# A change to a kernel

A Trainium2 kernel in raw Bass. Each change is traced through the code before it is run; then its result is given, and at the end why.

## The inputs

From the reference program:

~~~python
kernel_name = 'mk_xattn_seq_d2_seqx_r4_65af5c'
~~~

The reference program's inputs, by name, type and shape:

~~~text
x: float32 [4, 1024, 256]
ctx_1024: float32 [4, 154, 256]
L0_xattn_Wq1: float32 [256, 256]
L0_xattn_Wkv1: float32 [256, 512]
L0_xattn_Wo1: float32 [256, 256]
L0_xattn_bo1: float32 [256]
L0_xattn_Wq2: float32 [256, 256]
L0_xattn_Wkv2: float32 [256, 512]
L0_xattn_Wo2: float32 [256, 256]
L0_xattn_bo2: float32 [256]
L0_xattn_Wff1: float32 [256, 2048]
L0_xattn_bff1: float32 [2048]
L0_xattn_Wff2: float32 [1024, 256]
L0_xattn_bff2: float32 [256]
L0_xattn_ln1_s: float32 [256]
L0_xattn_ln1_b: float32 [256]
L0_xattn_ln2_s: float32 [256]
L0_xattn_ln2_b: float32 [256]
L0_xattn_ln3_s: float32 [256]
L0_xattn_ln3_b: float32 [256]
L1_xattn_Wq: float32 [256, 256]
L1_xattn_bq: float32 [256]
L1_xattn_Wk: float32 [256, 256]
L1_xattn_bk: float32 [256]
L1_xattn_Wv: float32 [256, 256]
L1_xattn_bv: float32 [256]
~~~

## The kernel

This version passes the check below. Parts that the changes do not touch are left out, as marked.

~~~python
from contextlib import ExitStack
import concourse.bass as bass
from concourse import mybir
F32 = mybir.dt.float32
BF16 = mybir.dt.bfloat16
F32R = mybir.dt.float32r
ALU = mybir.AluOpType
ACT = mybir.ActivationFunctionType
AX_X = mybir.AxisListType.X
P = 128
B, S, D = 4, 1024, 256
H, DH = 16, 16
KD = D // P
CTX = 154
CT = CTX // 2
NCT = B * 2
CH = 256
TT = CH // P
NCH = B * S // CH
G = 4
W = P // G
VW = DH + 1
HG = H // G
CPB = S // CH
NU = NCH * HG
KT = S // P
SLOTS = HG * KT
PAIRS = G * TT
FF = 4 * D
FM = FF // P
PR2 = 5
# ... lines 32 to 34 left out
PART_AT = ((0, 1, 2), (2, 1, 0))
STACK = ((0, 1, 0), (1, 2, 2))
ROWS = 6 * DH
# ... lines 38 to 51 stand in the diff
def max_tiles(place):
# ... lines 53 to 61 stand in the diff
    ctx = ExitStack()
    with ctx:
# ... lines 64 to 67 left out
        def sem(name):
            return ctx.enter_context(nc.semaphore(name))
# ... lines 70 to 80 left out
        wq1 = sb("wq1", [P, KD, D])
        wkv1 = sb("wkv1", [P, KD, 2 * D])
# ... lines 83 to 94 left out
        bff1 = cols[:, 0:2 * FM]
# ... lines 96 to 110 left out
        pre_x = sb("pre_x", [P, TT, D])
# ... lines 112 to 115 left out
        pre_yT = sb("pre_yT", [P, KD, CH])
        qk_parts = [sb(f"qk_parts{i}", [P, 3, KD * CH], BF16) for i in range(2)]
        qk_f = [sb(f"qk_f{i}", [P, KD * CH]) for i in range(2)]
# ... lines 119 to 130 left out
        q2st_full = sb("q2st", [P, H, CH], BF16)
        q2st = q2st_full[0:ROWS + SHIFT, :, :]
        k2st = sb("k2st", [ROWS + SHIFT, H, CTX], BF16)
# ... lines 134 to 138 left out
        mx2 = sb("mx2", [P, H, TT])
        sh2_hi = sb("sh2_hi", [H * TT, P], BF16)
        sh2_lo = sb("sh2_lo", [H * TT, P], BF16)
        probs2_full = sb("probs2", [P, PR2, 2 * CH])
        probs2 = probs2_full[0:CT, :, :]
# ... lines 144 to 146 left out
        hT = sb("hT", [P, FM, CH])
# ... lines 148 to 179 left out
        ps_max = [ps(f"ps_max{i}", [P, 512]) for i in range(2)]
        ps_s = [ps(f"ps_s{i}", [P, 512]) for i in range(2)]
        ps_o = ps("ps_o", [P, 512])
# ... lines 183 to 191 stand in the diff
        s_const = sem("setup_constants")
# ... lines 193 to 223 left out
        a_T = sem("pre_turned")
        a_y = sem("pre_y")
        a_p = [sem("pre_q"), sem("pre_k")]
        a_f = [sem("pre_q_copied"), sem("pre_k_copied")]
        a_hi = [sem("pre_q_hi"), sem("pre_k_hi")]
        a_rest = [sem("pre_q_rest"), sem("pre_k_rest")]
        a_mid = [sem("pre_q_mid"), sem("pre_k_mid")]
# ... lines 231 to 237 stand in the diff
        g_mt = sem("att_max_tile")
# ... lines 239 to 252 left out
        c_xb = [sem(f"{c}_x_bias") for c in ("mid", "last", "last_end")]
        c_den = [sem(f"{c}_den_loaded") for c in ("mid", "last")]
        c_rd = [sem(f"{c}_inv_den") for c in ("mid", "last")]
        c_inv = [sem(f"{c}_inv_stored") for c in ("mid", "last")]
        c_on = [sem(f"{c}_o_normed") for c in ("mid", "last")]
        c_wo = [sem(f"{c}_wo") for c in ("mid", "last")]
        c_x = [sem(f"{c}_x") for c in ("mid", "last", "last_end")]
        c_st = [sem(f"{c}_stats") for c in ("mid", "last")]
        c_mv = [sem(f"{c}_mean_var") for c in ("mid", "last")]
        c_ve = [sem(f"{c}_var_eps") for c in ("mid", "last")]
        c_rs = [sem(f"{c}_rstd") for c in ("mid", "last")]
        c_xn = [sem(f"{c}_normalised") for c in ("mid", "last")]
        c_T = [sem(f"{c}_turned") for c in ("mid", "last", "last_end")]
        c_y = [sem(f"{c}_y") for c in ("mid", "last", "last_end")]
# ... lines 267 to 269 left out
        c_q2f = sem("mid_q2_copied")
# ... lines 271 to 277 left out
        c_mx = sem("cross_max")
# ... lines 279 to 283 left out
        c_e = sem("cross_exp")
        c_av = sem("cross_pv")
        c_o = sem("cross_o_copied")
# ... lines 287 to 292 left out
        c_h = sem("last_hidden")
# ... lines 294 to 304 left out
        Q2F = 6
        def q2_heads(f):
            h0 = 3 * (f % Q2F)
            return f // Q2F, h0, min(3, H - h0)
# ... lines 309 to 337 stand in the diff
        block = ctx.enter_context(nc.Block())
        @block.sync
        def _(sp):
# ... lines 341 to 348 left out
            at = 0
# ... lines 350 to 369 left out
            def context():
# ... lines 371 to 379 left out
                for i in range(2):
                    span = slice(i * B * CTX // 2, (i + 1) * B * CTX // 2)
                    sp.dma_start(m_s[D:D + 1, span], m_bias[i]).then_inc(s_store, 16)
                sp.wait_ge(s_v2c, NCT)
                sp.dma_start(v2_s.rearrange("(c p) n -> p c n", p=CT), v2_all).then_inc(s_store, 16)
                sp.wait_ge(s_vpb, NCT)
                sp.dma_start(vp_s.rearrange("(c p) n -> p c n", p=CT), vp_all).then_inc(s_store, 16)
                sp.wait_ge(s_store, 9 * 16)
# ... lines 388 to 405 stand in the diff
                yield
            def load_stack(unit):
# ... lines 408 to 414 stand in the diff
                    sp.dma_start(kst[0:3 * DH, heads, :], parts_s[1].rearrange(
                        "(b a j x) k s -> b a k x j s", b=B, a=2, j=G)[b, a, k]).then_inc(g_stack[g], 16)
# ... lines 417 to 449 left out
            def mid(o):
# ... lines 451 to 454 left out
                for i in range(2):
                    sp.wait_ge(g_ost[i], (o + 1) * HG // 2 * 16)
# ... lines 457 to 461 left out
                store_inv(0, rows)
# ... lines 463 to 470 stand in the diff
                yield
            def load_cross(o):
                b = o // (S // CH)
                sp.wait_ge(c_s, o * H)
                sp.wait_ge(c_q2st, (o + 1) * 16)
                q2, k2 = [x.rearrange("x (e k) s -> x e (k s)", k=KD) for x in (q2st, k2st[:, :, :])]
                sp.dma_start(q2[0:3 * DH, :, :], q2_s.rearrange("(o e x) k s -> o x e (k s)", o=NCH, e=H // KD)[o]
                             ).then_inc(c_q2stack, 16)
                sp.dma_start(k2[0:3 * DH, :, :], k2_s.rearrange("(e x) b n -> b x e n", e=H // KD)[b]
                             ).then_inc(c_kv, 16)
                for i in range(3):
                    rows = slice((3 + i) * DH, (4 + i) * DH)
                    sp.dma_start(q2[rows, :, :], q2_s.rearrange(
                        "(o e d t) k s -> o t d e (k s)", o=NCH, e=H // KD, t=3)[o, STACK[0][i]]
                                 ).then_inc(c_q2stack, 16)
                    sp.dma_start(k2[rows, :, :], k2_s.rearrange(
                        "(e d t) b n -> b t d e n", e=H // KD, t=3)[b, STACK[1][i]]).then_inc(c_kv, 16)
# ... lines 488 to 504 stand in the diff
                sp.wait_ge(c_o, o * 4 + 2 * e + 2)
                sp.dma_start(o2_s.rearrange("(o e g p) s -> o e p g s", e=2, g=2, p=P)[o, e],
                             o2_sb[:, e, :].rearrange("p (g s) -> p g s", g=2)).then_inc(c_ost, 16)
            def last(o):
# ... lines 509 to 515 left out
                sp.dma_start(m3[:, :, :], m_s[0:D, :].rearrange("(k p) (b n) -> b p k n", p=P, b=B)[b]).then_inc(c_o2, 16)
                sp.wait_ge(c_av3, o)
                sp.dma_start(vp[:, :, :], vp_s.rearrange("(b a p) n -> b p a n", b=B, p=CT)[b]).then_inc(c_o2, 16)
                yield
                sp.wait_ge(c_rd[1], o + 1)
                store_inv(1, rows)
# ... lines 522 to 529 stand in the diff
                yield
            def store_o(unit):
                sp.wait_ge(g_o, unit + 1)
                sp.dma_start(o1_s[unit * P:(unit + 1) * P, :], o_sb[:, unit % 2, :]).then_inc(g_ost[unit % 2], 16)
# ... lines 534 to 541 stand in the diff
                        heads = slice(unit % HG * G, (unit % HG + 1) * G)
                        for row_, part in ((ROWS, sh_hi), (ROWS + 1, sh_lo)):
                            sp.dma_start(qst[row_:row_ + 1, heads, :].rearrange("a j (q p) -> a (j q) p", p=P),
                                         part[:, :]).then_inc(g_shl, 16)
                def att_work(slot, place):
                    done = first + slot // KT - 1
# ... lines 548 to 562 stand in the diff
                load_values(0, g)
            context()
            run(body, range(MAX_LAG, NIT))
            sp.wait_ge(c_outst, NCH * 16)
        @block.gpsimd
        def _(pool):
# ... lines 569 to 602 left out
            def parts(x, part, at, copied, hi_ready, rest_ready, mid_ready, lo_ready, count):
                hi, mid, lo = [part[:, i, :] for i in at]
                pool.wait_ge(hi_ready, count)
                pool.wait_ge(copied, count)
                nc.gpsimd.tensor_tensor(x[:, :], x[:, :], hi, ALU.subtract).then_inc(rest_ready, 1)
                pool.wait_ge(rest_ready, count)
                nc.gpsimd.tensor_copy(mid, x[:, :]).then_inc(mid_ready, 1)
# ... lines 610 to 660 stand in the diff
        @block.scalar
        def _(act):
            act.wait_ge(s_colT, 1)
            nc.scalar.copy(cols[:, :], ps_o[:, 0:2 * FM + 8 * KD]).then_inc(s_cols, 1)
            act.wait_ge(s_cols, 1)
            act.wait_ge(s_const, 6)
            def context():
# ... lines 668 to 676 left out
                for f in range(4):
                    k, span = f // 2, slice((f % 2) * half, (f % 2 + 1) * half)
# ... lines 679 to 685 left out
                for g in range(2 * KD + 2):
                    k, span = g // 2, slice((g % 2) * half, (g % 2 + 1) * half)
# ... lines 688 to 699 left out
                for i in range(KD * FF1_PIECES):
                    nc.scalar.copy(*ff1_piece(wff1[0], i)).then_inc(s_ffhi, 1)
            def affine(dst, src, layer, done):
                for k in range(KD):
# ... lines 704 to 756 stand in the diff
                        nc.scalar.copy(o2_sb[:, g // 2, (g % 2) * CH:(g % 2 + 1) * CH],
# ... lines 758 to 773 stand in the diff
                                         bias=b_tanh[:, m:m + 1]).then_inc(c_th, 1)
# ... lines 775 to 785 stand in the diff
                    nc.scalar.activation(p3[:, i, :], ps_last[:, i * CH:i * CH + CTX], ACT.Exp,
                                         bias=nm3[:, i:i + 1], accum_out=sum3[:, i:i + 1]).then_inc(c_e3, 1)
# ... lines 788 to 795 stand in the diff
                def exp_tile(step, pair):
# ... lines 797 to 799 left out
                    nc.scalar.activation(probs[:, step % 2, 2 * pair:2 * pair + 2, :].rearrange("p j q -> p (j q)"),
                                         ps_s[pair][:, :], ACT.Exp, scale=SCALE).then_inc(g_e, 1)
# ... lines 802 to 805 left out
                def att_work(slot, place):
# ... lines 807 to 812 left out
                    if slot % KT == 0 and slot and place == SUB - 1:
                        o_copy(step // KT - 1)
# ... lines 815 to 821 stand in the diff
        @block.vector
        def _(dve):
            def context():
                for tile in (kst, k2st):
                    nc.vector.memset(tile[ROWS:ROWS + SHIFT, :, :], 1.0).then_inc(s_ones, 1)
# ... lines 827 to 847 left out
            def normalise(dst, x, mean_var, rstd_, done):
                for i in range(TT):
# ... lines 850 to 863 stand in the diff
            def norm_o(which, sums, invs):
# ... lines 865 to 867 left out
            def residual(which, dst, bank, x, o):
                dve.wait_ge(c_xb[which], o + 1)
                nc.vector.tensor_tensor(dst[:, :, :].rearrange("p i d -> p (i d)"), bank[:, :],
# ... lines 871 to 883 stand in the diff
                residual(0, x1[o % 2], ps_pre, x0, o)
                stats(x1[o % 2], st[0], mv[0], c_st[0], c_mv[0], o * 2)
# ... lines 886 to 914 stand in the diff
                stats(x2, st[1], mv[1], c_st[1], c_mv[1], o * 2)
# ... lines 916 to 923 left out
                for m in range(FM):
                    dve.wait_ge(c_th, o * FM + m + 1)
                    dve.wait_ge(c_gb, o * FM + m + 1)
# ... lines 927 to 940 stand in the diff
                                        AX_X, ALU.max).then_inc(c_mx3, 1)
                dve.wait_ge(c_mx3, o + 1)
                nc.vector.tensor_scalar(nm3[:, :], mx3[:, :], -1.0, None, ALU.mult).then_inc(c_nm3, 1)
                yield
# ... lines 945 to 957 stand in the diff
                dve.wait_ge(hi_done, count)
# ... lines 959 to 966 stand in the diff
                        negative(ps_max[0][0:PAIRS, 0:P], sh_hi, sh_lo, g_shi, g_slo, unit)
                    if not 0 <= unit < NU:
                        return
                    for i in range(max_tiles(place - 1), max_tiles(place)):
                        dve.wait_ge(g_mt, unit * 2 * PAIRS + i + 1)
                        nc.vector.tensor_reduce(mxh[:, i // 2, i % 2:i % 2 + 1], ps_max[i % 2][:, :], AX_X,
                                                ALU.max).then_inc(g_mx, 1)
                    if place == MAX_PAIRED:
# ... lines 975 to 981 stand in the diff
        @block.tensor
        def _(pe):
            mm = nc.tensor.matmul
            pe.wait_ge(s_load, N_FIRST * 16)
            pe.wait_ge(s_const, 2)
            nc.tensor.transpose(ps_o[:, 0:2 * FM + 8 * KD], cols_n, ident[0:2 * FM + 8 * KD, 0:2 * FM + 8 * KD]
                                ).then_inc(s_colT, 1)
# ... lines 989 to 994 stand in the diff
                    for k in range(KD):
                        last = nc.tensor.transpose(ps_w[c % 3][:, k * P:k * P + CT], ctx_n[:, c, k * P:(k + 1) * P],
# ... lines 997 to 1007 left out
                for f in range(4):
                    m, span = f // 2, slice((f % 2) * half, (f % 2 + 1) * half)
# ... lines 1010 to 1044 left out
            def turn(bank, x):
                for k in range(KD):
                    for i in range(TT):
                        last = nc.tensor.transpose(bank[:, k * CH + i * P:k * CH + (i + 1) * P],
                                                   x[:, i, k * P:(k + 1) * P], ident[:, :])
                return last
            def project(bank, w, y):
                for m in range(KD):
                    for k in range(KD):
                        last = mm(bank[:, m * CH:(m + 1) * CH], w[:, k, m * P:(m + 1) * P], y[:, k, :],
                                  start=(k == 0), stop=(k == KD - 1))
                return last
            def project_rows(bank, y, w):
                for i in range(TT):
                    for k in range(KD):
                        last = mm(bank[:, i * D:(i + 1) * D], y[:, k, i * P:(i + 1) * P], w[:, k, :],
# ... lines 1061 to 1143 stand in the diff
                                last = mm(ps_cross[j * W:j * W + VW, 0:CH],
                                          v2[:, a, i * VW:(i + 1) * VW], probs2[:, i % PR2, a * CH:(a + 1) * CH],
                                          start=(a == 0), stop=(a == 1), tile_position=(0, j * W))
# ... lines 1147 to 1173 stand in the diff
                    yield
                pe.wait_ge(c_h, (o + 1) * FM)
                for q in range(4):
                    i = q // 2
                    for m in range((q % 2) * FM // 2, (q % 2 + 1) * FM // 2):
                        last = mm(ps_last[:, i * D:(i + 1) * D], hT[:, m, i * P:(i + 1) * P], wff2[:, m, :],
                                  start=(m == 0), stop=(m == FM - 1))
# ... lines 1181 to 1187 stand in the diff
                pe.wait_ge(c_y[2], o + 1)
                for i in range(TT):
# ... lines 1190 to 1192 left out
# ... lines 1193 to 1199 stand in the diff
                        last = nc.tensor.transpose(ps_last[0:CT, a * CH + i * P:a * CH + (i + 1) * P],
# ... lines 1201 to 1204 left out
                for i in range(TT):
                    for a in range(2):
                        last = mm(ps_last[:, i * D:(i + 1) * D], p3T[:, a, i * P:(i + 1) * P], vp[:, a, :],
# ... lines 1208 to 1218 stand in the diff
                    if not 0 <= unit < NU:
                        return
                    c, g = divmod(unit, HG)
                    for i in range(max_tiles(place - 1), max_tiles(place)):
                        h, q, k = g * G + i // 2 // TT, i // 2 % TT, i % 2
                        if i == 0:
                            pe.wait_ge(g_stack[g], (c + 1 + c // CPB + 1) * 64)
                            pe.wait_ge(g_slo, unit)
                        pe.wait_ge(g_mx, unit * 2 * PAIRS + max(0, i - 1))
                        mm(ps_max[i % 2][:, :], qst[0:ROWS, h, q * P:(q + 1) * P],
                           kst[0:ROWS, h, k * 512:(k + 1) * 512], start=True, stop=True).then_inc(g_mt, 1)
                def scores(step, pair):
                    unit, kt = divmod(step, KT)
# ... lines 1232 to 1251 left out
                def att_work(slot, place):
# ... lines 1253 to 1260 left out
# ... lines 1261 to 1267 stand in the diff
VECTORS = ["L0_xattn_bff1"] + [f"L0_xattn_ln{i + 1}_{c}" for c in "sb" for i in range(3)] + [
# ... lines 1269 to 1291 left out
~~~

## The check

Each version is built for the chip and then run in the instruction-level simulator with its race detector on. The run must end, and the outputs must be finite and agree with the reference within bounds. A version can fail by a data race, a semaphore race, a deadlock, NaN or inf, wrong values, a read of memory that it has not written, or a refusal by the build. The simulator fills memory that was never written with NaN and refuses most reads of bytes that still belong to an earlier tile.

## Change 1, to the kernel above

~~~diff
--- before.py
+++ after.py
@@ -38,14 +38,41 @@
 SHIFT = 2
 MAX_LAG, ATT_LAG, MID_LAG, CROSS_LAG, LAST_LAG = 4, 5, 6, 6, 7
 NIT = NCH + LAST_LAG
-PRE_SLOTS = (-3, -2, -1, 0, 1, 2, 3, 5)
-MID_SLOTS = (0, 2, 3, 4, 5, 6, 7, 8, 9, 10, 11)
-LAST_SLOTS = (0, 2, 4, 6, 7, 8, 9) + tuple(range(10, 18)) + (18, 19, 20, 21, 22, 23, 24, 25, 26, 27, 29)
 SUB = 3
-CROSS_PLACES = (38,) + tuple(42 + 9 * i // 5 for i in range(12)) + (64, 66, 68) + tuple(70 + 5 * i // 4 for i in range(20))
-CROSS_LOAD = 12
-MID_STEPS, CROSS_STEPS, LAST_STEPS = len(MID_SLOTS), len(CROSS_PLACES), len(LAST_SLOTS)
-PV_PLACE, LAST_PLACE = 1, 1
+PLACES = SUB * SLOTS
+def at(slot, place=0):
+    return SUB * slot + place
+PRE = dict(
+    SP=(at(1, 2), at(6), at(8, 2)),
+    DVE=(at(-3, 1), at(-2, 1)),
+    POOL=(at(-3, 2), at(4), at(6, 1)),
+    PE=(at(0, 2), at(2, 2), at(4, 2), at(6, 2)),
+    ACT=(at(1, 1), at(3, 1), at(5, 1), at(7, 1)))
+MID = dict(
+    SP=(at(0, 1), at(2, 2), at(3, 1), at(11)),
+    DVE=(at(2, 1), at(4, 1), at(5, 2), at(6, 2)),
+    POOL=(at(1, 1), at(6, 1), at(9, 1)),
+    PE=(at(5), at(7, 1), at(8, 1)),
+    ACT=(at(8), at(9)))
+FF1_AT, FF2_AT, CROSS_AT = at(10), at(19, 1), at(23)
+MAX_AT = (at(13, 2), at(14, 2), at(15, 2), at(16, 2), at(17, 2)) + tuple(at(18, 1) + i for i in range(7))
+SCORE_AT = tuple(CROSS_AT + 3 * i // 2 for i in range(H))
+LAST = dict(
+    SP=(at(0, 2), at(2, 2), at(3, 2), at(29)),
+    DVE=(at(2, 2), at(5), at(7), at(7, 2), at(9, 1)) + tuple(FF1_AT + SUB * m + 4 for m in range(FM)) + (
+        FF2_AT + 10, FF2_AT + 15, FF2_AT + 21, FF2_AT + 26),
+    POOL=(at(0, 2), at(7, 1), at(9)),
+    PE=(at(6), at(8)) + tuple(FF1_AT + SUB * m for m in range(FM)) + tuple(FF2_AT + i * 5 // 2 for i in range(4)) + (
+        FF2_AT + 11, FF2_AT + 14, FF2_AT + 20, FF2_AT + 23),
+    ACT=(at(8, 2),) + tuple(FF1_AT + SUB * m + 3 for m in range(FM)) + (FF2_AT + 12, FF2_AT + 18, FF2_AT + 21))
+CROSS = dict(
+    SP=(at(11, 1), at(21, 2), SCORE_AT[7] + 6, PLACES),
+    DVE=MAX_AT + (at(21),),
+    POOL=(),
+    PE=MAX_AT + (at(20, 2),) + tuple(
+        x for h in range(H) for x in (SCORE_AT[h],) + (SCORE_AT[h] + 2,) * (h % G == G - 1)),
+    ACT=tuple(x for h in range(H) for x in (SCORE_AT[h] + 1,) + (SCORE_AT[h] + 3,) * (h % G == G - 1)))
+PV_PLACE = 1
 LEAD = 2
 MAX_TURN, MAX_FIRST, MAX_LAST, MAX_PAIRED = 0, 1, 21, 22
 O_STORE, UNIT_LOAD = 0, 2
@@ -53,9 +80,9 @@
     if place < MAX_FIRST:
         return 0
     return min(2 * PAIRS, -(-(place + 1 - MAX_FIRST) * 2 * PAIRS // (MAX_LAST + 1 - MAX_FIRST)))
-def max_unit(n, at):
-    unit = HG * (n - ATT_LAG) + at // (SUB * KT) + LEAD
-    return unit, at % (SUB * KT)
+def max_unit(n, now):
+    unit = HG * (n - ATT_LAG) + now // (SUB * KT) + LEAD
+    return unit, now % (SUB * KT)
 def alone(n):
     return n >= NCH + ATT_LAG
 def xattn_kernel(nc, t, out):
@@ -183,9 +210,15 @@
         ps_last = ps("ps_last", [P, 512])
         ps_cross = ps("ps_cross", [P, 512])
         ps_pre = ps("ps_pre", [P, 512])
-        cross_max_banks = ([ps_cross, ps_pre], ps_s)
-        cross_banks = ([ps_cross, ps_cross], ps_s)
-        last_banks = ([ps_last, ps_last], [ps_last, ps_max[0]])
+        def max_bank(f, spare):
+            if spare:
+                return ps_s[f % 2]
+            return ps_cross if f < 5 or f % 2 == 0 else ps_pre
+        def max_before(f, spare):
+            return next((e for e in reversed(range(f)) if max_bank(e, spare) is max_bank(f, spare)), -1) + 1
+        def score_bank(h, spare):
+            return ps_s[h % 2] if spare else ps_pre
+        ff1_banks = [ps_last, ps_pre]
         ps_w = [ps_last, ps_cross, ps_max[0]]
         s_load = sem("setup_pre_loaded")
         s_load2 = sem("setup_rest_loaded")
@@ -231,7 +264,7 @@
         a_lo = [sem("pre_q_lo"), sem("pre_k_lo")]
         a_v = sem("pre_v")
         a_vc = sem("pre_v_copied")
-        a_qkst = sem("pre_parts_stored")
+        a_qkst = [sem("pre_q_stored"), sem("pre_k_stored")]
         a_vst = sem("pre_v_stored")
         g_stack = [sem(f"att_stacks_loaded{i}") for i in range(HG)]
         g_v = [sem(f"att_values_loaded{i}") for i in range(HG)]
@@ -309,29 +342,25 @@
         def run(body, iterations):
             for n in iterations:
                 body(n, ATT_LAG <= n < NCH + ATT_LAG)
-        def walk(n, chains, pre, mid, cross, last, att_work, max_work, tail, loads=lambda slot: None,
-                 late_last=False):
-            def advance(kind, make, lag, table, at, span):
-                for first in (n, n + 1):
-                    for _ in range(table.count(at - span * (first - n))):
+        def walk(engine, n, chains, pre, mid, cross, last, att_work, max_work, tail, loads=lambda slot: None):
+            def advance(name, places, make, lag, now):
+                for first in (n - 1, n, n + 1):
+                    for _ in range(places[engine].count(now - PLACES * (first - n))):
                         index = first - lag
                         if 0 <= index < NCH:
-                            if (kind, index) not in chains:
-                                chains[kind, index] = make(index)
-                            next(chains[kind, index])
+                            if (name, index) not in chains:
+                                chains[name, index] = make(index)
+                            next(chains[name, index])
             for slot in range(SLOTS):
                 for place in range(SUB):
-                    max_work(SUB * slot + place)
+                    now = at(slot, place)
+                    max_work(now)
                     att_work(slot, place)
-                    if place == LAST_PLACE and not late_last:
-                        advance("last", last, LAST_LAG, LAST_SLOTS, slot, SLOTS)
-                    if place == SUB - 1:
-                        advance("pre", pre, 0, PRE_SLOTS, slot, SLOTS)
-                        advance("mid", mid, MID_LAG, MID_SLOTS, slot, SLOTS)
-                        if late_last:
-                            advance("last", last, LAST_LAG, LAST_SLOTS, slot, SLOTS)
-                        loads(slot)
-                    advance("cross", cross, CROSS_LAG, CROSS_PLACES, SUB * slot + place, SUB * SLOTS)
+                    advance("pre", PRE, pre, 0, now)
+                    advance("mid", MID, mid, MID_LAG, now)
+                    advance("last", LAST, last, LAST_LAG, now)
+                    advance("cross", CROSS, cross, CROSS_LAG, now)
+                loads(slot)
             tail()
             if n == NIT - 1:
                 assert all(next(work, None) is None for work in chains.values())
@@ -388,18 +417,18 @@
                 for k in range(KD):
                     sp.dma_start(ff1_raw[k], t["L0_xattn_Wff1"][k * P:(k + 1) * P, :]).then_inc(s_ff, 16)
             def pre(p):
-                for _ in range(4):
-                    yield
                 sp.wait_ge(a_T, p + 1)
                 if p + 1 < NCH:
                     load_x(p + 1)
-                for _ in range(3):
-                    yield
+                yield
                 b, c = p // (S // CH), p % (S // CH)
                 for kind in range(2):
                     sp.wait_ge(a_lo[kind], p + 1)
                     sp.dma_start(parts_s[kind].rearrange("(b p t) k (c s) -> b c p (t k) s", b=B, p=P, s=CH)[b, c],
-                                 qk_parts[kind][:, :, :].rearrange("p t (k s) -> p (t k) s", k=KD)).then_inc(a_qkst, 16)
+                                 qk_parts[kind][:, :, :].rearrange("p t (k s) -> p (t k) s", k=KD)
+                                 ).then_inc(a_qkst[kind], 16)
+                    if kind == 0:
+                        yield
                 sp.wait_ge(a_vc, p + 1)
                 sp.dma_start(v_s.rearrange("(c i p) n -> c p i n", i=TT, p=P)[p],
                              v_sb[:, :, :, :].rearrange("p i h w -> p i (h w)")).then_inc(a_vst, 16)
@@ -408,7 +437,8 @@
                 c, g = divmod(unit, HG)
                 b, k, a = c // CPB, g // 2, g % 2
                 heads = slice(g * G, (g + 1) * G)
-                sp.wait_ge(a_qkst, (b + 1) * CPB * 32)
+                for kind in range(2):
+                    sp.wait_ge(a_qkst[kind], (b + 1) * CPB * 16)
                 if c:
                     sp.wait_ge(g_s, (unit - HG + 1) * 2 * KT)
                 if c % CPB == 0:
@@ -463,8 +493,7 @@
                 yield
                 sp.wait_ge(c_inv[0], (o + 1) * 16)
                 load_inv(den, rows, c_in)
-                for _ in range(MID_STEPS - 3):
-                    yield
+                yield
                 sp.wait_ge(c_q2lo, o + 1)
                 sp.dma_start(q2_s.rearrange("(o p t) k s -> o p (t k s)", p=P, t=3)[o],
                              q2_parts[:, :, :].rearrange("p t n -> p (t n)")).then_inc(c_q2st, 16)
@@ -488,17 +517,15 @@
                 sp.wait_ge(c_av, o * 4)
                 sp.dma_start(v2[:, :, :], v2_s.rearrange("(b a p) n -> b p a n", b=B, p=CT)[b]).then_inc(c_kv, 16)
             def cross(o):
-                for _ in range(14):
-                    yield
+                load_cross(o)
+                yield
                 sp.wait_ge(c_slo, o + 1)
                 for row_, part in ((ROWS, sh2_hi), (ROWS + 1, sh2_lo)):
                     sp.dma_start(q2st[row_:row_ + 1, :, :].rearrange("a h (i p) -> a (h i) p", i=TT),
                                  part[:, :]).then_inc(c_shl, 16)
-                for _ in range(11):
-                    yield
+                yield
                 store_o2(o, 0)
-                for _ in range(10):
-                    yield
+                yield
                 store_o2(o, 1)
                 yield
             def store_o2(o, e):
@@ -522,8 +549,7 @@
                 yield
                 sp.wait_ge(c_inv[1], (o + 1) * 16)
                 load_inv(den2, rows, c_o2)
-                for _ in range(LAST_STEPS - 3):
-                    yield
+                yield
                 sp.wait_ge(c_out, (o + 1) * 2)
                 sp.dma_start(out.rearrange("b s d -> (b s) d").rearrange(
                     "(c i p) d -> c p i d", i=TT, p=P)[o], xb[:, :, :]).then_inc(c_outst, 16)
@@ -534,8 +560,8 @@
             chains = {}
             def body(n, has_att):
                 first = HG * (n - ATT_LAG)
-                def max_work(at):
-                    unit, place = max_unit(n, at)
+                def max_work(now):
+                    unit, place = max_unit(n, now)
                     if place == MAX_TURN and 0 < unit <= NU:
                         unit -= 1
                         sp.wait_ge(g_slo, unit + 1)
@@ -548,15 +574,13 @@
                     if slot % KT == O_STORE and place == 0 and 0 <= done < NU:
                         store_o(done)
                 def loads(slot):
-                    g, at = divmod(slot, KT)
+                    g, k = divmod(slot, KT)
                     done = first + g - 1
-                    if at == UNIT_LOAD and 0 <= done and done + HG < NU:
+                    if k == UNIT_LOAD and 0 <= done and done + HG < NU:
                         load_stack(done + HG)
                         if (done // HG + 1) % CPB == 0:
                             load_values((done // HG + 1) // CPB, done % HG)
-                    if slot == CROSS_LOAD and 0 <= n - CROSS_LAG < NCH:
-                        load_cross(n - CROSS_LAG)
-                walk(n, chains, pre, mid, cross, last, att_work, max_work, lambda: None, loads)
+                walk("SP", n, chains, pre, mid, cross, last, att_work, max_work, lambda: None, loads)
             run(body, range(-1, MAX_LAG))
             for g in range(HG):
                 load_stack(g)
@@ -610,51 +634,39 @@
                 pool.wait_ge(mid_ready, count)
                 nc.gpsimd.tensor_tensor(lo, x[:, :], mid, ALU.subtract).then_inc(lo_ready, 1)
             def pre(p):
-                yield
                 rstd(pre_mv, pre_ve, pre_rs, a_mv, a_ve, a_rs, p + 1)
-                for _ in range(3):
-                    yield
-                pool.wait_ge(a_qkst, p * 32)
+                yield
                 for i in range(2):
+                    pool.wait_ge(a_qkst[i], p * 16)
                     parts(qk_f[i], qk_parts[i], PART_AT[i], a_f[i], a_hi[i], a_rest[i], a_mid[i], a_lo[i], p + 1)
-                    yield
-                for _ in range(2):
                     yield
             def add_bias(dst, x, bias, done):
                 for i in range(TT):
                     last = nc.gpsimd.tensor_tensor(dst[:, i, :], x[:, i, :], bias[:, :], ALU.add)
                 last.then_inc(done, 1)
             def mid(o):
-                yield
                 pool.wait_ge(c_x0, (o + 1) * 16)
                 add_bias(x0, x0, bo1, c_xb[0])
-                for _ in range(4):
-                    yield
+                yield
                 rstd(mv[0], ve[0], rs[0], c_mv[0], c_ve[0], c_rs[0], o + 1)
-                for _ in range(4):
-                    yield
+                yield
                 pool.wait_ge(c_q2st, o * 16)
                 parts(q2_f, q2_parts, PART_AT[0], c_q2f, c_q2hi, c_q2rest, c_q2mid, c_q2lo, o + 1)
                 yield
-                yield
             def cross(o):
-                for _ in range(CROSS_STEPS):
-                    yield
+                yield
             def last(o):
                 pool.wait_ge(c_outst, o * 16)
                 add_bias(xb, x1[o % 2], bo2, c_xb[1])
-                for _ in range(4):
-                    yield
+                yield
                 rstd(mv[1], ve[1], rs[1], c_mv[1], c_ve[1], c_rs[1], o + 1)
                 yield
                 pool.wait_ge(c_x[1], o + 1)
                 add_bias(xb, x2, bff2, c_xb[2])
-                for _ in range(LAST_STEPS - 5):
-                    yield
+                yield
             chains = {}
             def body(n, has_att):
-                walk(n, chains, pre, mid, cross, last, lambda slot, place: None, lambda at: None, lambda: None,
-                     late_last=True)
+                walk("POOL", n, chains, pre, mid, cross, last, lambda slot, place: None, lambda now: None, lambda: None)
             run(body, range(-1, MAX_LAG))
             context()
             run(body, range(MAX_LAG, NIT))
@@ -704,53 +716,44 @@
                     nc.scalar.activation(dst[:, k, :], src[:, k * CH:(k + 1) * CH], ACT.Identity,
                                          scale=ln_s[:, layer, k:k + 1], bias=ln_b[:, layer, k:k + 1]).then_inc(done, 1)
             def pre(p):
-                for _ in range(3):
-                    yield
                 act.wait_ge(a_T, p + 1)
-                affine(pre_yT, ps_pre, 0, a_y)
+                affine(pre_yT, ps_cross, 0, a_y)
                 yield
                 for i in range(2):
                     act.wait_ge(a_p[i], p + 1)
                     act.wait_ge(a_lo[i], p)
-                    act.wait_ge(a_qkst, p * 32)
+                    act.wait_ge(a_qkst[i], p * 16)
                     if i == 0:
                         act.wait_ge(c_q2st, max(0, p - MID_LAG) * 16)
-                    nc.scalar.copy(qk_parts[i][:, PART_AT[i][0], :], ps_pre[:, :]).then_inc(a_hi[i], 1)
-                    nc.scalar.copy(qk_f[i][:, :], ps_pre[:, :]).then_inc(a_f[i], 1)
+                    nc.scalar.copy(qk_parts[i][:, PART_AT[i][0], :], ps_cross[:, :]).then_inc(a_hi[i], 1)
+                    nc.scalar.copy(qk_f[i][:, :], ps_cross[:, :]).then_inc(a_f[i], 1)
                     yield
                 act.wait_ge(a_vst, p * 16)
                 act.wait_ge(a_v, p + 1)
                 nc.scalar.copy(v_sb[:, :, :, 0:DH].rearrange("p i h d -> p (i h) d"),
-                               ps_pre[:, :].rearrange("p (n d) -> p n d", d=DH)).then_inc(a_vc, 1)
-                yield
+                               ps_cross[:, :].rearrange("p (n d) -> p n d", d=DH)).then_inc(a_vc, 1)
                 yield
             def mid(o):
-                for _ in range(7):
-                    yield
                 act.wait_ge(c_T[0], o + 1)
                 affine(oT, ps_pre, 1, c_y[0])
                 yield
                 act.wait_ge(c_q2, o + 1)
                 act.wait_ge(c_q2lo, o)
                 act.wait_ge(c_q2st, o * 16)
-                act.wait_ge(a_qkst, min(NCH, o + MID_LAG + 1) * 32)
+                act.wait_ge(a_qkst[0], min(NCH, o + MID_LAG + 1) * 16)
                 nc.scalar.copy(q2_parts[:, PART_AT[0][0], :], ps_pre[:, :]).then_inc(c_q2hi, 1)
                 nc.scalar.copy(q2_f[:, :], ps_pre[:, :]).then_inc(c_q2f, 1)
                 yield
-                yield
-                yield
             def cross(o):
                 spare = alone(o + CROSS_LAG)
-                for _ in range(16):
-                    yield
                 for h in range(H):
                     act.wait_ge(c_s, o * H + h + 1)
                     act.wait_ge(c_av, o * 4 + max(0, (h - PR2) // G + 1))
-                    nc.scalar.activation(probs2[:, h % PR2, :], cross_banks[spare][h % 2][0:CT, :], ACT.Exp,
+                    nc.scalar.activation(probs2[:, h % PR2, :], score_bank(h, spare)[0:CT, :], ACT.Exp,
                                          scale=SCALE).then_inc(c_e, 1)
                     yield
-                    if h % G == 0 and h or h == H - 1:
-                        g = max(0, h - 1) // G
+                    if h % G == G - 1:
+                        g = h // G
                         if g == 0:
                             act.wait_ge(c_ost, o * 32)
                         act.wait_ge(c_av, o * 4 + g + 1)
@@ -758,16 +761,13 @@
                                        ps_cross[:, 0:CH]).then_inc(c_o, 1)
                         yield
             def last(o):
-                spare = alone(o + LAST_LAG)
-                for _ in range(6):
-                    yield
                 act.wait_ge(c_T[1], o + 1)
                 affine(den2, ps_last, 2, c_y[1])
                 act.wait_ge(c_y[1], (o + 1) * 2)
                 nc.scalar.copy(y3[0][:, :, :], den2[:, :, :]).then_inc(c_y3hi, 1)
                 yield
                 for m in range(FM):
-                    bank = last_banks[spare][m % 2]
+                    bank = ff1_banks[m % 2]
                     act.wait_ge(c_f1, o * FM + m + 1)
                     act.wait_ge(c_h, o * FM + max(0, m - 1))
                     nc.scalar.activation(th[:, m % 2, :], bank[:, CH:2 * CH], ACT.Tanh, scale=GELU_A / 2,
@@ -775,11 +775,8 @@
                     nc.scalar.activation(gb[:, m % 2, :], bank[:, CH:2 * CH], ACT.Identity, scale=0.5,
                                          bias=b_half[:, m:m + 1]).then_inc(c_gb, 1)
                     yield
-                for _ in range(5):
-                    yield
                 act.wait_ge(c_T[2], o + 1)
                 nc.scalar.copy(den2[:, :, :].rearrange("p k s -> p (k s)"), ps_last[:, :]).then_inc(c_y[2], 1)
-                yield
                 yield
                 act.wait_ge(c_nm3, o + 1)
                 for i in range(TT):
@@ -788,8 +785,6 @@
                 yield
                 act.wait_ge(c_pT, o + 1)
                 nc.scalar.copy(p3T[:, :, :].rearrange("p a s -> p (a s)"), ps_last[0:CT, :]).then_inc(c_pTc, 1)
-                yield
-                yield
                 yield
             chains = {}
             def body(n, has_att):
@@ -815,7 +810,7 @@
                 def tail():
                     if has_att:
                         o_copy(HG * (n - ATT_LAG + 1) - 1)
-                walk(n, chains, pre, mid, cross, last, att_work, lambda at: None, tail)
+                walk("ACT", n, chains, pre, mid, cross, last, att_work, lambda now: None, tail)
             run(body, range(-1, MAX_LAG))
             context()
             run(body, range(MAX_LAG, NIT))
@@ -850,14 +845,12 @@
                     nc.vector.tensor_scalar(dst[:, i, :], x[:, i, :], mean_var[:, i, 0:1], rstd_[:, i:i + 1],
                                             ALU.subtract, ALU.mult).then_inc(done, 1)
             def pre(p):
-                yield
                 dve.wait_ge(a_x, (p + 1) * 16)
                 stats(pre_x, pre_st, pre_mv, a_st, a_mv, p * 2)
                 yield
                 dve.wait_ge(a_rs, p + 1)
                 normalise(pre_x, pre_x, pre_mv, pre_rs, a_xn)
-                for _ in range(6):
-                    yield
+                yield
             def invert(which, o):
                 dve.wait_ge(c_den[which], (o + 1) * 16)
                 nc.vector.reciprocal(den_c[which][:, :], den_c[which][:, :]).then_inc(c_rd[which], 1)
@@ -871,13 +864,10 @@
                                         x[:, :, :].rearrange("p i d -> p (i d)"), ALU.add).then_inc(c_x[which], 1)
                 dve.wait_ge(c_x[which], o + 1)
             def mid(o):
-                yield
                 invert(0, o)
-                yield
                 yield
                 dve.wait_ge(c_in, (o + 1) * 64)
                 norm_o(0, oT, den)
-                yield
                 yield
                 dve.wait_ge(c_wo[0], o + 1)
                 dve.wait_ge(c_xb[1], max(0, o - 1))
@@ -886,29 +876,23 @@
                 yield
                 dve.wait_ge(c_rs[0], o + 1)
                 normalise(den_rows, x1[o % 2], mv[0], rs[0], c_xn[0])
-                for _ in range(5):
-                    yield
+                yield
             def cross(o):
                 spare = alone(o + CROSS_LAG)
-                yield
                 for f in range(2 * Q2F):
                     i, h0, nh = q2_heads(f)
                     dve.wait_ge(c_mt, o * 2 * Q2F + f + 1)
-                    nc.vector.tensor_reduce(mx2[:, h0:h0 + nh, i], cross_max_banks[spare][f % 2][:, 0:nh * CTX].rearrange(
+                    nc.vector.tensor_reduce(mx2[:, h0:h0 + nh, i], max_bank(f, spare)[:, 0:nh * CTX].rearrange(
                         "p (h n) -> p h n", h=nh), AX_X, ALU.max).then_inc(c_mx, 1)
                     yield
                 dve.wait_ge(c_mT, o + 1)
                 negative(ps_cross[0:H * TT, 0:P], sh2_hi, sh2_lo, c_shi, c_slo, o + 1)
-                for _ in range(CROSS_STEPS - 13):
-                    yield
+                yield
             def last(o):
-                spare = alone(o + LAST_LAG)
-                yield
                 invert(1, o)
                 yield
                 dve.wait_ge(c_o2, (o + 1) * 112)
                 norm_o(1, oT2, den2)
-                yield
                 yield
                 dve.wait_ge(c_wo[1], o + 1)
                 residual(1, x2, ps_last, xb, o)
@@ -927,14 +911,11 @@
                     nc.vector.scalar_tensor_tensor(th[:, m % 2, :], th[:, m % 2, :], 1.0, gb[:, m % 2, :],
                                                    ALU.add, ALU.mult).then_inc(c_gt, 1)
                     dve.wait_ge(c_gt, o * FM + m + 1)
-                    nc.vector.scalar_tensor_tensor(hT[:, m, :], last_banks[spare][m % 2][:, 0:CH], bff1[:, m:m + 1],
+                    nc.vector.scalar_tensor_tensor(hT[:, m, :], ff1_banks[m % 2][:, 0:CH], bff1[:, m:m + 1],
                                                    th[:, m % 2, :], ALU.add, ALU.mult).then_inc(c_h, 1)
-                    yield
-                for _ in range(4):
                     yield
                 dve.wait_ge(c_f2, o + 1)
                 residual(2, x2, ps_last, xb, o)
-                yield
                 yield
                 dve.wait_ge(c_s3, o + 1)
                 nc.vector.tensor_reduce(mx3[:, :], ps_last[:, :].rearrange("p (i n) -> p i n", i=TT)[:, :, 0:CTX],
@@ -945,13 +926,11 @@
                 dve.wait_ge(c_e3, (o + 1) * TT)
                 nc.vector.reciprocal(inv3[:, :], sum3[:, :]).then_inc(c_inv3, 1)
                 yield
-                yield
                 dve.wait_ge(c_inv3, o + 1)
                 dve.wait_ge(c_av3, o + 1)
                 for i in range(TT):
                     nc.vector.scalar_tensor_tensor(xb[:, i, :], ps_last[:, i * D:(i + 1) * D], inv3[:, i:i + 1],
                                                    x2[:, i, :], ALU.mult, ALU.add).then_inc(c_out, 1)
-                yield
                 yield
             def negative(src, hi, lo, hi_done, lo_done, count):
                 nc.vector.tensor_scalar(hi[:, :], src, -1.0, None, ALU.mult).then_inc(hi_done, 1)
@@ -959,8 +938,8 @@
                 nc.vector.scalar_tensor_tensor(lo[:, :], src, -1.0, hi[:, :], ALU.mult, ALU.subtract).then_inc(lo_done, 1)
             chains = {}
             def body(n, has_att):
-                def max_work(at):
-                    unit, place = max_unit(n, at)
+                def max_work(now):
+                    unit, place = max_unit(n, now)
                     if place == MAX_TURN and 0 < unit <= NU:
                         dve.wait_ge(g_mT, unit)
                         dve.wait_ge(g_shl, (unit - 1) * 32)
@@ -975,7 +954,7 @@
                         dve.wait_ge(g_mx, (unit + 1) * 2 * PAIRS)
                         dve.wait_ge(g_mT, unit)
                         nc.vector.tensor_reduce(mxq[:, :], mxh[:, :, :], AX_X, ALU.max).then_inc(g_mp, 1)
-                walk(n, chains, pre, mid, cross, last, lambda slot, place: None, max_work, lambda: None, late_last=True)
+                walk("DVE", n, chains, pre, mid, cross, last, lambda slot, place: None, max_work, lambda: None)
             run(body, range(-1, MAX_LAG))
             context()
             run(body, range(MAX_LAG, NIT))
@@ -989,6 +968,7 @@
             pe.wait_ge(s_const, 6)
             def context():
                 pe.wait_ge(s_load2, N_REST * 16)
+                pe.wait_ge(a_vc, MAX_LAG)
                 for c in range(NCT):
                     if c >= 3:
                         pe.wait_ge(s_ctT, c - 2)
@@ -1061,83 +1041,70 @@
                                   start=(k == 0), stop=(k == KD - 1))
                 return last
             def pre(p):
-                for _ in range(3):
-                    yield
                 pe.wait_ge(a_vc, p)
-                pe.wait_ge(c_q2f, max(0, p - MID_LAG))
-                pe.wait_ge(c_mx, max(0, p - CROSS_LAG) * 2 * Q2F)
+                pe.wait_ge(c_o, max(0, p - CROSS_LAG) * 4)
                 pe.wait_ge(a_xn, (p + 1) * 2)
-                turn(ps_pre, pre_x).then_inc(a_T, 1)
+                turn(ps_cross, pre_x).then_inc(a_T, 1)
                 yield
                 pe.wait_ge(a_y, (p + 1) * 2)
-                project(ps_pre, wq1, pre_yT).then_inc(a_p[0], 1)
+                project(ps_cross, wq1, pre_yT).then_inc(a_p[0], 1)
                 yield
                 pe.wait_ge(a_f[0], p + 1)
-                project(ps_pre, wkv1, pre_yT).then_inc(a_p[1], 1)
+                project(ps_cross, wkv1, pre_yT).then_inc(a_p[1], 1)
                 yield
                 pe.wait_ge(a_f[1], p + 1)
-                project_rows(ps_pre, pre_yT, wkv1[:, :, D:2 * D]).then_inc(a_v, 1)
-                yield
+                project_rows(ps_cross, pre_yT, wkv1[:, :, D:2 * D]).then_inc(a_v, 1)
                 yield
             def mid(o):
-                for _ in range(4):
-                    yield
-                pe.wait_ge(a_vc, min(NCH, o + MID_LAG + 1))
-                pe.wait_ge(c_mx, o * 2 * Q2F)
-                pe.wait_ge(c_q2f, o)
+                pe.wait_ge(c_e, o * H)
+                pe.wait_ge(c_h, max(0, o - 1) * FM)
                 pe.wait_ge(c_on[0], o + 1)
                 project_rows(ps_pre, oT, wo1).then_inc(c_wo[0], 1)
                 yield
-                yield
-                yield
                 pe.wait_ge(c_xn[0], (o + 1) * 2)
                 turn(ps_pre, den_rows).then_inc(c_T[0], 1)
                 yield
                 pe.wait_ge(c_y[0], (o + 1) * 2)
                 project(ps_pre, wq2, oT).then_inc(c_q2, 1)
                 yield
-                yield
-                yield
             def cross(o):
                 spare = alone(o + CROSS_LAG)
-                yield
                 pe.wait_ge(s_fflo, KD * FF1_PIECES)
                 for f in range(2 * Q2F):
                     if f == 0:
                         pe.wait_ge(c_q2stack, (o + 1) * 64)
                         pe.wait_ge(c_kv, (o + 1) * 80)
+                        pe.wait_ge(a_vc, min(NCH, o + CROSS_LAG + 1))
                         pe.wait_ge(c_o, o * 4)
+                    elif max_before(f, spare):
+                        pe.wait_ge(c_mx, o * 2 * Q2F + max_before(f, spare))
                     else:
-                        pe.wait_ge(c_mx, o * 2 * Q2F + f - 1)
+                        pe.wait_ge(c_h, max(0, o - 1 + 1) * FM)
                     i, h0, nh = q2_heads(f)
                     for j in range(nh):
-                        last = mm(cross_max_banks[spare][f % 2][:, j * CTX:(j + 1) * CTX], q2st[0:ROWS, h0 + j, i * P:(i + 1) * P],
+                        last = mm(max_bank(f, spare)[:, j * CTX:(j + 1) * CTX], q2st[0:ROWS, h0 + j, i * P:(i + 1) * P],
                                   k2st[0:ROWS, h0 + j, :], start=True, stop=True)
                     last.then_inc(c_mt, 1)
                     yield
                 pe.wait_ge(c_mx, (o + 1) * 2 * Q2F)
                 nc.tensor.transpose(ps_cross[0:H * TT, 0:P], mx2[:, :, :].rearrange("p h i -> p (h i)"),
                                     ident[:, :]).then_inc(c_mT, 1)
-                for _ in range(3):
-                    yield
+                yield
                 for h in range(H):
                     if h == 0:
                         pe.wait_ge(c_shl, (o + 1) * 32)
-                    elif h % G == 1 and h > 1 and not spare:
-                        pe.wait_ge(c_o, o * 4 + h // G)
                     else:
                         pe.wait_ge(c_e, o * H + h - spare)
-                    at = h % (H // KD) * KD + h // (H // KD)
+                    at_ = h % (H // KD) * KD + h // (H // KD)
                     for a in range(2):
-                        last = mm(cross_banks[spare][h % 2][0:CT, a * CH:(a + 1) * CH], k2st[:, at, a * CT:(a + 1) * CT],
-                                  q2st[:, at, :], start=True, stop=True)
+                        last = mm(score_bank(h, spare)[0:CT, a * CH:(a + 1) * CH], k2st[:, at_, a * CT:(a + 1) * CT],
+                                  q2st[:, at_, :], start=True, stop=True)
                     last.then_inc(c_s, 1)
                     yield
-                    if h % G == 0 and h or h == H - 1:
-                        g = max(0, h - 1) // G
+                    if h % G == G - 1:
+                        g = h // G
                         pe.wait_ge(c_e, o * H + h + 1)
-                        if spare:
-                            pe.wait_ge(c_o, o * 4 + g)
+                        pe.wait_ge(c_o, o * 4 + g)
                         for a in range(2):
                             for j in range(G):
                                 i = G * g + j
@@ -1147,27 +1114,24 @@
                         last.then_inc(c_av, 1)
                         yield
             def last(o):
-                spare = alone(o + LAST_LAG)
-                for _ in range(3):
-                    yield
                 pe.wait_ge(c_on[1], o + 1)
                 pe.wait_ge(c_out, o * 2)
                 project_rows(ps_last, oT2, wo2).then_inc(c_wo[1], 1)
                 yield
-                yield
-                yield
                 pe.wait_ge(c_xn[1], (o + 1) * 2)
                 turn(ps_last, oT2_rows).then_inc(c_T[1], 1)
                 yield
                 pe.wait_ge(c_y3lo, o + 1)
                 for m in range(FM):
-                    if m > spare:
-                        pe.wait_ge(c_h, o * FM + m - spare)
+                    if m == 1:
+                        pe.wait_ge(c_q2f, min(NCH, o + LAST_LAG - MID_LAG + 1))
+                    elif m > 1:
+                        pe.wait_ge(c_h, o * FM + m - 1)
                     for part in range(2):
                         cols_ = slice((part * FM + m) * P, (part * FM + m + 1) * P)
                         terms = [(k, w, y) for k in range(KD) for w, y in ((0, 0), (0, 1), (1, 0))]
                         for i, (k, w, y) in enumerate(terms):
-                            last = mm(last_banks[spare][m % 2][:, part * CH:(part + 1) * CH],
+                            last = mm(ff1_banks[m % 2][:, part * CH:(part + 1) * CH],
                                       wff1[w][:, k, cols_], y3[y][:, k, :],
                                       start=(i == 0), stop=(i == len(terms) - 1))
                     last.then_inc(c_f1, 1)
@@ -1181,7 +1145,6 @@
                     if q == 3:
                         last.then_inc(c_f2, 1)
                     yield
-                yield
                 pe.wait_ge(c_x[2], o + 1)
                 turn(ps_last, x2).then_inc(c_T[2], 1)
                 yield
@@ -1193,7 +1156,6 @@
                     last = mm(ps_last[:, i * CH:i * CH + CTX], ones[:, :], m3_b[:, :], start=False, stop=True)
                 last.then_inc(c_s3, 1)
                 yield
-                yield
                 pe.wait_ge(c_e3, (o + 1) * TT)
                 for a in range(2):
                     for i in range(TT):
@@ -1208,11 +1170,10 @@
                                   start=(a == 0), stop=(a == 1))
                 last.then_inc(c_av3, 1)
                 yield
-                yield
             chains = {}
             def body(n, has_att):
-                def max_work(at):
-                    unit, place = max_unit(n, at)
+                def max_work(now):
+                    unit, place = max_unit(n, now)
                     if place == MAX_TURN and 0 < unit <= NU:
                         pe.wait_ge(g_mp, unit)
                         nc.tensor.transpose(ps_max[0][0:PAIRS, 0:P], mxq[:, :], ident[:, :]).then_inc(g_mT, 1)
@@ -1261,7 +1222,7 @@
                 def tail():
                     if has_att:
                         values(SLOTS * (n - ATT_LAG + 1) - 1)
-                walk(n, chains, pre, mid, cross, last, att_work, max_work, tail)
+                walk("PE", n, chains, pre, mid, cross, last, att_work, max_work, tail)
             run(body, range(-1, MAX_LAG))
             context()
             run(body, range(MAX_LAG, NIT))
~~~

### Trace

1. The diff in order.
- Slot tables become per-engine dicts `PRE`, `MID`, `LAST`, `CROSS` of places. `at()` is a module function.
- `cross_max_banks`, `cross_banks` and `last_banks` become `max_bank`, `max_before`, `score_bank` and `ff1_banks`.
- `a_qkst` splits into two semaphores.
- `walk` takes an engine name and looks up `places[engine]`, with `first` in n-1, n, n+1.
- SP: padding yields go, and `load_cross` moves into the cross chain.
- POOL: padding goes, and `a_qkst[i]` is waited per part.
- ACT: pre reads `ps_cross`, scores come from `score_bank`, and the o copy follows h%G==3.
- DVE: same banks, fewer yields.
- PE: context waits `a_vc`. Pre writes `ps_cross`, mid writes `ps_pre`, and the cross maxima have new waits (`c_mx` through `max_before`, else `c_h`). Scores and FF1 use the new banks.

2. Constants. NCH = 4*1024/256 = 16, HG = 4, KT = 8, SLOTS = 32, PLACES = 96, FM = 8, NIT = 23. `at(s,p)` = 3s+p. FF1_AT = 30, FF2_AT = 58, CROSS_AT = 69. MAX_AT = 41, 44, 47, 50, 53, 55, 56, 57, 58, 59, 60, 61. SCORE_AT = 69, 70, 72, 73, 75, 76, 78, 79, 81, 82, 84, 85, 87, 88, 90, 91.

3. Does the `at = 0` in the SP body break `walk`? That name is local to `_(sp)`, while `walk` is a sibling function of the kernel and resolves the module's `at`. `loads` renames its local to `k`. Closed.

4. Do table lengths match yields, so that `next` raises no StopIteration?
- Pre: SP 3, DVE 2, POOL 3, PE 4, ACT 4, each equal to its yields.
- Mid: PE 3, ACT 2, POOL 3, DVE 4. SP has one left-out yield, deduced from the old total (11 = x+1+8+1), giving 4.
- Last: PE 2+8+4+4 = 18, ACT 1+8+3 = 12, DVE 2+3+8+4 = 17 (the three middle ones fit the old total of 26), SP 4, POOL 3.
- Cross: PE 12+1+20, ACT 20, DVE 13, SP 4, POOL 0 (never advanced).

All agree. SP's offset of 96 is reached through `first = n-1`.

5. Pre on `ps_cross`: PE at 2, 8, 14, 20; ACT at 4, 10, 16, 22. PE waits `c_o` >= (p-6)*4, which is every o copy of cross(p-7), done at place 94 of the previous iteration. Cross f=0 at 41 waits `a_vc` >= o+7, met by ACT at 22. Ordered both ways, without a cycle.

6. Does the setup context race with pre(4) on `ps_cross`? `pe.wait_ge(a_vc, MAX_LAG)` covers its entry. At its exit, the waits that evacuate the later uses of `ps_w[1]` are left out, so nothing can be concluded there.

7. Mid on `ps_pre`: PE at 15 waits `c_e` >= o*16 (scores of cross(o-1), previous iteration) and `c_h` >= (o-1)*8 (last(o-2), previous iteration). FF1 m=1 at 33 waits `c_q2f` >= o+2, given by mid(o+1) on ACT at 27. All producers come earlier.

8. Split `a_qkst`: ACT mid waits `a_qkst[0]` >= (o+7)*16 at 27, and SP stores q at 18. `load_stack` waits both kinds. A DMA's semaphore of 16 means the whole transfer landed, as the Trainium skill's DMA page states, so one 16 per kind suffices.

9. Scores, ordinary case: h=1 at 70 waits `c_e` >= o*16+1, and ACT's exp 0 stands at 70 and needs only score 0 at 69. PV0 and score 4 share place 75, and the generator takes PV0 first. PV1 at 81 waits copy 0 at 76. Exp 5 waits `c_av` for PV0, and exp 9 for PV1; five probs slots suffice. No cycle.

10. Maxima, ordinary case (`spare` false). Banks: f=0..4 `ps_cross`, f=5 `ps_pre`, then alternating. `max_before` for f=1..4 gives 1..4, each met by DVE at the place of f-1. For f=5 it gives 0, so the code takes
`pe.wait_ge(c_h, max(0, o - 1 + 1) * FM)` = o*8.
At n = o+6 the chain last(o-1) runs, and DVE's m=7 is at 30+21+4 = 55. PE's f=5 is also at 55, and PE's FF1 m=7 was issued at 51. The count can be reached. f=7 gives 6 and f=6 gives 5. Sound.

11. Maxima in the spare case. `alone(n)` is n >= 21, so cross(15), run at n = 21, has `spare = alone(15 + 6)` true. `max_bank(f, True)` is `ps_s[f % 2]`. For f=1, `range(1)` holds only e=0, on `ps_s[0]`, which is not `ps_s[1]`; `next(..., -1) + 1` = 0. That is falsy and f is not 0, so the same `else` branch runs, now at place 44 instead of 55. Is the count available there?

12. The wait at f=1 is `c_h` >= 15*8 = 120. `c_h` gains one per m of each last chain, on DVE. last(0)..last(13) give 112; last(14) belongs to n = 21 (14+7). To reach 120, all eight m of last(14) are needed.

13. PE's program at n = 21: FF1 m is issued at 30+3m: 30, 33, 36, 39, 42 for m=0..4, then m=5 at 45, 48, 51. The cross f=1 step comes at 44, before m=5. PE's stream halts at the wait, so `c_f1` stops at 14*8+5 = 117. DVE's m=5 needs PE's m=5 through `c_f1`, so `c_h` can reach at most 117.

14. Could anything else raise `c_h`? Only `.then_inc(c_h, 1)` in DVE's `last` is printed, driven by PE's matmuls in this one in-order stream. The TensorE page of the Trainium skill lets only LDWEIGHTS move ahead of in-flight matmuls; MATMULs stay in program order and no FF1 matmul passes a blocked wait. PE waits for work that stands behind its own wait.

15. Remaining places: at n = 21 the score waits use h-1 with two `ps_s` banks, which is consistent. The SP store at place 96 falls in n = 22. No other cycle appears.

16. Weighing: the hang at n = 21 holds on every schedule, because it follows from PE's program order and the count 120 against a possible 117. A race at the context exit rests on unseen lines and ranks below it. The forecast is a deadlock of the PE stream, with DVE, ACT and SP then waiting on it.

Verdict before the run: it deadlocks (chance of passing: 4 in 100).

### Result

The version deadlocked.

~~~text
DeadlockException: Deadlock detected!
simulate(): machine quiescent with 47 timeline(s) still parked — deadlock:
  core 0 I-12524: parked on SemWait { wait: SyncWait { sync_type: semaphore, id: 219, ant_name: Some("cross_max_tile"), wait_mode: sem_ge_imm, wait_value: Some(182), wait_reg: None }, receive_overhead_ns: 7 }
  core 0 I-1870: parked on SemWait { wait: SyncWait { sync_type: semaphore, id: 223, ant_name: Some("cross_shift_lo"), wait_mode: sem_ge_imm, wait_value: Some(16), wait_reg: None }, receive_overhead_ns: 0 }
  core 0 I-25835: parked on SemWait { wait: SyncWait { sync_type: semaphore, id: 235, ant_name: Some("last_hidden"), wait_mode: sem_ge_imm, wait_value: Some(120), wait_reg: None }, receive_overhead_ns: 29 }
~~~

## Trying a fix

Steps 11 to 13 found it: `last_hidden` at 120 is PE's f=1 wait in cross(15), issued ahead of its own m=5 work. `cross_max_tile` at 182 = 15*12+2 is DVE waiting for that tile. On `ps_s[1]` no `ps_pre` guard is needed.

~~~diff
--- before.py
+++ after.py
@@ -1079,6 +1079,6 @@
                     elif max_before(f, spare):
                         pe.wait_ge(c_mx, o * 2 * Q2F + max_before(f, spare))
-                    else:
-                        pe.wait_ge(c_h, max(0, o - 1 + 1) * FM)
+                    elif not spare:
+                        pe.wait_ge(c_h, o * FM)
                     i, h0, nh = q2_heads(f)
                     for j in range(nh):
~~~

In cross(15), f=1 now issues to `ps_s[1]` without `c_h`, so PE reaches FF1 m=5. Ordinary iterations keep the guard at f=5. The risk is a missing order against the last attention scores in `ps_s[1]`; the old f=1 wait covered only cross(14) maxima, and f=0 has no exp wait either, so PE's earlier values likely supply it. Races at left-out lines or in the final iterations remain possible but look less likely than a pass. Chance of passing: 86 in 100.

The patched version passed the check.

The pass confirms that, with the spare f=1 wait gone, the run ends with right values. It does not name what orders `ps_s[1]` after the last attention scores; the try's appeal to PE's earlier values is a guess at left-out lines. The patch cures the hang and gives up no part of the change. `o * FM` equals the old count, and the code shows no other place to mend. The patched version was not run on a chip.

## Why change 1 failed

The rule comes from the code: each engine's stream is in order, and only DVE's `last`, fed by PE's FF1 matmuls, raises `c_h`, so PE may ask only for counts whose matmuls it has already issued. Before the change, f=1 waited on `c_mx` for o*12, all from earlier cross chains, and no maximum waited on `c_h`. A chip would likely hang too (not run): the Trainium skill's page on debugging hangs lists unsatisfiable semaphore waits as a cause.

The trace in hindsight. The forecast was right, by the true cause. Steps 11 to 13 decided it. One number is loose in step 13, and again in step 16: "`c_h` can reach at most 117" holds as a bound, but 117 is not reached. DVE meets its own f=1 wait at place 44 before its m=4 at 30+12+4 = 46, so the count stops at 14*8+4 = 116. Step 4 deduced SP's mid yields, and step 6 left the setup context open, both over left-out lines. The patched version has the same lines there and passed, which settles both, the second for the simulator only.

To carry over. When a bank choice depends on a flag and a fallback branch guards one particular bank, list which indices reach that branch under each flag value, and check in the waiting engine's own program order that the work behind the count it asks for is issued before the wait.
